# A change to a kernel

A Trainium2 kernel in raw Bass. Each change is traced through the code before it is run; then its result is given, and at the end why.

## The inputs

The reference program's inputs, by name, type and shape:

~~~text
x: float32 [2, 256, 64, 64]
L0_conv_gn_gamma: float32 [256]
L0_conv_gn_beta: float32 [256]
L0_conv_w_qkv: float32 [768, 256]
L0_conv_w_proj: float32 [256, 256]
L0_conv_b_proj: float32 [256]
L1_conv_W: float32 [256, 4]
L1_conv_b: float32 [256]
L2_conv_w1: float32 [64, 256]
L2_conv_bn1_g: float32 [64]
L2_conv_bn1_b: float32 [64]
L2_conv_bn1_m: float32 [64]
L2_conv_bn1_v: float32 [64]
L2_conv_woff: float32 [27, 64, 3, 3]
L2_conv_boff: float32 [27]
L2_conv_w2: float32 [64, 64, 3, 3]
L2_conv_dcn_b: float32 [64]
L2_conv_bn2_g: float32 [64]
L2_conv_bn2_b: float32 [64]
L2_conv_bn2_m: float32 [64]
L2_conv_bn2_v: float32 [64]
L2_conv_w3: float32 [256, 64]
L2_conv_bn3_g: float32 [256]
L2_conv_bn3_b: float32 [256]
L2_conv_bn3_m: float32 [256]
L2_conv_bn3_v: float32 [256]
L3_conv_gn1_g: float32 [256]
L3_conv_gn1_b: float32 [256]
L3_conv_dw1: float32 [256, 1, 7, 7]
L3_conv_pw1: float32 [18, 256, 1, 1]
L3_conv_pwb1: float32 [18]
L3_conv_w1: float32 [256, 256, 3, 3]
L3_conv_b1: float32 [256]
L3_conv_gn2_g: float32 [256]
L3_conv_gn2_b: float32 [256]
L3_conv_dw2: float32 [256, 1, 7, 7]
L3_conv_pw2: float32 [18, 256, 1, 1]
L3_conv_pwb2: float32 [18]
L3_conv_w2: float32 [256, 256, 3, 3]
L3_conv_b2: float32 [256]
~~~

## The kernel

This version passes the check below. Parts that the changes do not touch are left out, as marked.

~~~python
from contextlib import ExitStack
import numpy as np
import concourse.bass as bass
from concourse import mybir
F32, F16, I32 = mybir.dt.float32, mybir.dt.float16, mybir.dt.int32
ALU = mybir.AluOpType
ACT = mybir.ActivationFunctionType
AX = mybir.AxisListType
B, C, H, W = 2, 256, 64, 64
PIX = H * W
CH = C // 128
NT = PIX // 128
NHEAD, D = 4, 64
CB = 64
EPS = 1e-5
CHUNK = 512
NCH = PIX // CHUNK
TY = H + 2
KK = 9
ROWS2, ROWS7 = H + 2, H + 6
O2, O3 = 27, 18
# ... lines 22 to 24 left out
QB = PIX // CHUNK
# ... lines 26 to 29 left out
GN0_G, GN0_B, BN3_G, BN3_B, BN3_M, BN3_V, GN1_G, GN1_B, B1, GN2_G, GN2_B, B2 = range(12)
BN1_G, BN1_B, BN1_M, BN1_V, DCN_B, BN2_G, BN2_B, BN2_M, BN2_V = range(9)
def program(nc, x, wqkv, wproj, pos_l, pos_r, vec, vec64, w1, woff, boff, w2, w3, dw, pw, pwb, wd,
            ident, mean32, mean8, sel2, sel3, base2, base3, out):
    ctx = ExitStack()
    with ctx:
        def sb(name, shape, dt=F32):
            return ctx.enter_context(nc.sbuf_tensor(name, shape, dt))
        def sem(name):
            return ctx.enter_context(nc.semaphore(name))
        table64 = [nc.dram_tensor(f"corners64_{b}", (TY * TY, 4 * CB), F32, kind="Internal").ap() for b in range(B)]
        table256 = [nc.dram_tensor(f"corners256_{b}", (TY * TY, 4 * C), F32, kind="Internal").ap() for b in range(B)]
        between = nc.dram_tensor("between", (128, CH, PIX), F32, kind="Internal").ap()
        resid = [nc.dram_tensor(f"resid{b}", (128, CH, PIX), F32, kind="Internal").ap() for b in range(B)]
        img1 = sb("img1", [128, CH, ROWS7 * W])
        X = img1[:, :, 3 * W:3 * W + PIX]
        wqkv_s = sb("wqkv_s", [128, CH, 3 * C])
        wproj_s = sb("wproj_s", [128, CH, C])
        pos_r_s = sb("pos_r_s", [38, C])
        vec_s = sb("vec_s", [128, 12, CH])
# ... lines 50 to 60 left out
        sel3_s = sb("sel3_s", [7 * O3, 7 + O3])
# ... lines 62 to 82 left out
            def f32(self, *dims, parts=128, dt=F32):
                n = int(np.prod(dims))
                words = n if dt != F16 else n // 2
                view = arena[0:parts, self.at:self.at + words]
                self.at += words
                assert self.at <= ARENA, self.at
                if dt != F32:
                    view = view.bitcast(dt)
                if len(dims) > 1:
                    names = "abcd"[:len(dims)]
                    view = view.rearrange(f"p ({' '.join(names)}) -> p {' '.join(names)}",
                                          **dict(zip(names, dims)))
                return view
# ... lines 96 to 105 left out
        RC = att.f32(CHUNK)
# ... lines 107 to 110 left out
        POSL = [att.f32(2, C, parts=38) for _ in range(2)]
        img0 = Carver().f32(CH, ROWS7 * W)
        IMG = [img0, img1]
        INNER = [im[:, :, 3 * W:3 * W + PIX] for im in IMG]
        side_at = CH * ROWS7 * W
        bot = Carver(side_at)
        HP2 = bot.f32(ROWS2 * W, parts=CB)
        TS2 = [bot.f32(4, CB)]
        T2 = [bot.f32(CHUNK, parts=3 * O2)]
        BASE2 = bot.f32(NT, O2)
        OFF2 = bot.f32(NT, O2)
        NS2 = bot.f32(CHUNK, parts=CB)
        TAPS = NCH * KK
# ... lines 124 to 130 stand in the diff
        TS3 = off.f32(4, C)
        FR3 = shared.f32(NT, O3)
        FL3 = shared.f32(NT, O3)
        W4_3 = off.f32((TAPS + 1) * 16)
        IDX3 = off.f32((TAPS + 3) * 4, dt=I32)
        local_at = max(bot.at, off.at)
# ... lines 137 to 145 left out
        H2 = [one.f32(128, parts=CB) for _ in range(2)]
        TS2.append(passing.f32(4, CB))
        T2.append(passing.f32(CHUNK, parts=3 * O2))
        MASK2 = passing.f32(NT, KK)
        FR2 = passing.f32(NT, O3)
        FL2 = passing.f32(NT, O3)
        CO2 = passing.f32(NT, O3)
        two = Carver(local_at)
        WD = two.f32(KK, CH, C)
        WS3 = two.f32(3, 16)
        IS3 = two.f32(3, 4, dt=I32)
        SAMP = [two.f32(4, C) for _ in range(3)]
# ... lines 158 to 163 stand in the diff
        dve_step = sem("dve_step")
        act_step = sem("act_step")
        pool_step = sem("pool_step")
# ... lines 167 to 195 left out
        x_back = sem("x_back")
        rectified = sem("rectified")
        borders = sem("borders")
# ... lines 199 to 204 stand in the diff
        tp_free = sem("tp_free")
        ts_ready = sem("ts_ready")
        ts_free0 = sem("ts_free0")
        ts_free1 = sem("ts_free1")
        t_ps = sem("t_ps")
        t_ready = sem("t_ready")
        off_ready = sem("off_ready")
# ... lines 212 to 221 left out
        e_free = sem("e_free")
        chain = sem("chain")
        st_ps = sem("st_ps")
        st_ready = sem("st_ready")
        prod_ready = sem("prod_ready")
# ... lines 227 to 232 stand in the diff
        wd_loaded = sem("wd_loaded")
        arrived = sem("arrived")
        go_act = sem("go_act")
# ... lines 236 to 245 left out
        def chunk(n):
            return bass.ds(n * CHUNK, CHUNK)
        units = [("k", 0, c) for c in range(QB)] + [("q", 0, c) for c in range(QB)]
        units += [("qk"[i % 2], 1, i // 2) for i in range(2 * QB)] + [("v", 0, j) for j in range(NT // 2)]
        first = list(range(QB + 2))
# ... lines 251 to 273 left out
        def _(sp):
# ... lines 275 to 303 left out
            for tab, cc in ((table64[0], CB), (table64[1], CB), (table256[0], C), (table256[1], C)):
                rows = tab.rearrange("(y x) c -> y x c", y=TY)
                for yy in (0, H, H + 1):
                    sp.dma_start(tab.rearrange("(y x) c -> y (x c)", y=TY)[yy, :].rearrange("(p f) -> p f", p=128),
                                     ZERO[:, 0:TY * 4 * cc // 128]).then_inc(borders, 16)
                for xx in (0, W, W + 1):
                    sp.dma_start(rows[1:H, xx, :], ZERO[0:H - 1, 0:4 * cc]).then_inc(borders, 16)
                n_borders += 6
            def table_writes(p, n, stage, table, cc):
                sp.wait_ge(ts_ready, 1)
                sp.sem_inc(ts_ready, -1)
                rows = table.rearrange("(y x) (k c) -> y x k c", y=TY, k=4)
                for dy in range(2):
                    for dx in range(2):
                        for r in range(2):
                            dst = rows[bass.ds(8 * n + r + 1 - dy, 4, 2), 1 - dx:1 - dx + W, 2 * dy + dx, :]
                            sp.dma_start(dst.rearrange("y x c -> x y c"),
                                             stage[r * W:(r + 1) * W, :, :]).then_inc(ts_free[p], 16)
# ... lines 322 to 379 left out
            for i in range(4):
                at = slice(i * PIX // 4, (i + 1) * PIX // 4)
                sp.dma_start(INNER[0][:, :, at], between[:, :, at]).then_inc(x_back, 16)
            meet()
            go()
            with sp.Fori(0, NCH // 2) as n2:
                for p in range(2):
                    table_writes(p, 2 * n2 + p, TS2[p], table64[1], CB)
# ... lines 388 to 395 left out
            def keep_residual(b, n):
                sp.wait_ge(rectified, CH * (n + 1))
                sp.dma_start(resid[b][:, :, chunk(n)], INNER[b][:, :, chunk(n)]).then_inc(spilled[0], 16)
            def tables_and_residuals(b, stage, table, cc):
# ... lines 400 to 417 stand in the diff
            go()
            tables_and_residuals(1, TS2[0], table64[0], CB)
            meet()
# ... lines 421 to 427 left out
            tables_and_residuals(0, TS3, table256[1], C)
            meet()
            sp.sem_inc(rectified, -CH * NCH)
            sp.sem_inc(weighted, -NT)
            sp.sem_inc(summed_up, -NT)
            go()
# ... lines 434 to 441 stand in the diff
            sp.sem_inc(evicted, -CH * NCH)
            go()
# ... lines 444 to 451 stand in the diff
            sp.sem_inc(evicted, -CH * NCH)
            go()
            sp.dma_start(WD, wd[1]).then_inc(wd_loaded, 16)
            fetch_residual(1)
            meet()
            go()
# ... lines 458 to 469 stand in the diff
            fetch_residual(0)
            meet()
            go()
            with sp.Fori(0, NCH) as g:
                group_done(0, g)
# ... lines 475 to 480 stand in the diff
        @block.gpsimd
        def _(pool):
            pool.memset(w2_s[:, 4, :], 0.0).then_inc(pool_step, 1)
            pool.wait_ge(pool_step, 1)
            pool.sem_inc(pool_step, -1)
            pool.memset(minus_half[:, :], -0.5).then_inc(pool_step, 1)
            pool.wait_ge(pool_step, 1)
            pool.sem_inc(pool_step, -1)
            pool.memset(ZERO, 0.0).then_inc(pool_step, 1)
            pool.wait_ge(pool_step, 1)
            pool.sem_inc(pool_step, -1)
# ... lines 492 to 502 left out
            for b in range(B):
                inverse_root(grs[:, :])
                for what, value in ((COEF, 0.0), (MSTAT, 0.0), (ONES, 1.0)):
                    pool.memset(what, value).then_inc(pool_step, 1)
                pool.wait_ge(pool_step, 3)
                pool.sem_inc(pool_step, -3)
                for h in range(2):
                    pool.memset(COEF[64 * h:64 * h + 1, :], ROW_COEF).then_inc(pool_step, 1)
                pool.wait_ge(pool_step, 2)
                pool.sem_inc(pool_step, -2)
# ... lines 513 to 530 left out
                for n in range(STEPS):
# ... lines 532 to 535 left out
                    if kc == 1:
                        pool.tensor_tensor(SUMS[u % 2][:, 0, :], P[(n - 1) % 4][:, 0, :], P[n % 4][:, 0, :],
                                           ALU.add).then_inc(sum_a, 2)
                    elif kc > 1:
                        pool.wait_ge(sum_a, n)
                        pool.tensor_tensor(SUMS[u % 2][:, 0, :], SUMS[u % 2][:, 0, :], P[n % 4][:, 0, :],
                                           ALU.add).then_inc(sum_a, 1)
# ... lines 543 to 554 left out
            for at in (0, (H + 1) * W):
                pool.memset(HP2[:, at:at + W], 0.0).then_inc(pool_step, 1)
            for at in (0, (H + 3) * W):
                for im in IMG:
                    pool.memset(im[:, :, at:at + 3 * W], 0.0).then_inc(pool_step, 1)
            pool.memset(IDX2[:, NT:NT + 4, :], 0).then_inc(pool_step, 1)
            pool.wait_ge(pool_step, 7)
            pool.sem_inc(pool_step, -7)
# ... lines 563 to 574 left out
            def gathers256(b):
                with pool.Fori(0, TAPS // 3) as i:
                    for k in range(3):
                        pool.wait_ge(is_ready, 1)
                        pool.sem_inc(is_ready, -1)
                        for t in range(4):
# ... lines 581 to 583 left out
                            pool.indirect_dma_start(
                                G3[4 * k + t].rearrange("p a c -> p (a c)"), None, table256[b],
# ... lines 586 to 588 left out
            meet()
            meet()
# ... lines 591 to 596 stand in the diff
            meet()
            pool.memset(IDX3[:, TAPS * 4:], 0).then_inc(pool_step, 1)
            pool.memset(W4_3[:, TAPS * 16:], 0.0).then_inc(pool_step, 1)
            pool.wait_ge(pool_step, 2)
            pool.sem_inc(pool_step, -2)
# ... lines 602 to 617 left out
        def _(pe):
            mm, tr = nc.tensor.matmul, nc.tensor.transpose
# ... lines 620 to 755 left out
            def offset_conv(table, img, halves, ksize, wts, tbuf, no, sel):
                ko = ksize * no
                def rows(blk, p):
                    first = True
                    for half in range(halves):
                        for ky in range(ksize):
                            last = mm(ps[0:ko, 2 + p, :], wts(half, ky), img(half)[:, bass.ds((8 * blk + ky) * W, CHUNK)],
                                      start=first, stop=(half == halves - 1 and ky == ksize - 1))
                            first = False
                    last.then_inc(t_ps, 1)
                def shifted(p):
                    pe.wait_ge(t_ready, 1)
                    pe.sem_inc(t_ready, -1)
# ... lines 769 to 773 left out
                    last.then_inc(off_ready, 1)
# ... lines 775 to 791 left out
            def table2(n, p):
# ... lines 793 to 796 left out
                for t in range(4):
                    last = tr(ps[:, 1, t * CB:(t + 1) * CB], HP2[:, bass.ds((8 * n + 1) * W + t * 128, 128)],
# ... lines 799 to 804 left out
            def side_shifted(tbuf, ksize, no, sel):
                pe.wait_ge(side_bank, 1)
                pe.sem_inc(side_bank, -1)
                for t in range(4):
# ... lines 809 to 814 stand in the diff
            def side_conv1(n):
                pe.wait_ge(side_bank, 1)
                pe.sem_inc(side_bank, -1)
                for half in range(CH):
                    last = mm(ps[0:CB, 5, :], w1_s[:, half, :], INNER[0][:, half, chunk(n)],
                              start=(half == 0), stop=(half == CH - 1))
                last.then_inc(h1_ready, 1)
            def side_table2():
                pe.wait_ge(stage_ready, 1)
                pe.sem_inc(stage_ready, -1)
                pe.wait_ge(side_bank, 1)
                pe.sem_inc(side_bank, -1)
# ... lines 827 to 829 left out
            def side_rows2(n):
                for ky in range(3):
                    last = mm(ps[0:3 * O2, 4, :], woff_s[:, ky, :], HP2[:, bass.ds((8 * n + ky) * W, CHUNK)],
                              start=(ky == 0), stop=(ky == 2))
                last.then_inc(t_ps, 1)
            def side_table3(part):
# ... lines 836 to 838 left out
                pe.wait_ge(side_bank, 1)
                pe.sem_inc(side_bank, -1)
# ... lines 841 to 846 left out
            def side_rows3(b, n, some):
                for i in some:
                    half, ky = i // 7, i % 7
                    last = mm(ps[0:7 * O3, 4, :], WO[:, half, ky, :], IMG[b][:, half, bass.ds((8 * n + ky) * W, CHUNK)],
                              start=(i == 0), stop=(i == 13))
                    if i == 13:
                        last.then_inc(t_ps, 1)
            def products64(side):
# ... lines 855 to 870 left out
                def mixed(p):
                    for i in range(5):
                        rows = 128 if i < 4 else CB
                        last = mm(ps[0:CB, 2, 0:128], w2_s[0:rows, i, :], SMT2[p][0:rows, i, :],
# ... lines 875 to 878 left out
                    pe.wait_ge(e_free, 1)
                    pe.sem_inc(e_free, -1)
                    for oh in range(CH):
                        last = mm(ps[:, 3, oh * 128:(oh + 1) * 128], w3_s[:, oh * 128:(oh + 1) * 128],
                                  H2[p], start=True, stop=True)
                    last.then_inc(e_ready, 1)
                def beside(n, q, first, ahead, last):
                    if side == 64:
                        if q == 0 and not last:
# ... lines 888 to 894 stand in the diff
                            side_rows2(n)
# ... lines 896 to 906 stand in the diff
                        if not (last and q == 3):
                            summed(4 * n + q + 1, (q + 1) % 4)
                        else:
                            staged_sums()
                        mixed(q % 2)
                if side == 64:
# ... lines 913 to 918 left out
                summed(0, 0, begins=True)
                four(0, first=True)
                with pe.Fori(1, NCH - 2) as n:
                    four(n)
                four(NCH - 2, ahead=False)
                four(NCH - 1, ahead=False, last=True)
                side_shifts_done()
# ... lines 926 to 932 stand in the diff
                        if t % 2 == 0:
                            pe.wait_ge(half_done, 2 * tap + t // 2 + 1 + NG // 2)
# ... lines 935 to 938 left out
                def tap(g, k):
                    if k == 0:
                        pe.wait_ge(evicted, CH * g + CH)
                    for oh in range(CH):
                        for half in range(CH):
                            last = mm(ps[:, 6 + oh, :],
                                      WD[:, k, half, oh * 128:(oh + 1) * 128], ST[k % 3][:, half, :],
                                      start=(k == 0 and half == 0), stop=(k == KK - 1 and half == CH - 1))
                        if k == KK - 1:
                            last.then_inc(o_ready, 1)
                    if k < KK - 1:
                        last.then_inc(st_free, 1)
# ... lines 951 to 954 left out
                        transposes(KK * g + k + 1, (k + 1) % 3)
                    tap(g, k)
# ... lines 957 to 968 stand in the diff
                            beside(g, k, first, last)
                        staged_tap(g, k, last and k == KK - 1)
                if side is not None:
# ... lines 972 to 977 left out
                nine(0, first=True)
                with pe.Fori(1, NCH - 1) as g:
                    nine(g)
# ... lines 981 to 987 stand in the diff
            meet()
            gn_means(mean8_s)
# ... lines 990 to 1008 left out
        def _(act):
            af = nc.scalar.activation
# ... lines 1011 to 1013 left out
            for b in range(B):
                act.wait_ge(scalar_in, 1)
                act.sem_inc(scalar_in, -1)
                af(X[:, 1, :], X[:, 1, :], ACT.Identity, scale=gsc[:, 1:2], bias=gbi[:, 1:2]).then_inc(act_step, 1)
# ... lines 1018 to 1026 left out
                def sums_copy(u):
# ... lines 1028 to 1030 left out
                    af(RC, ps[:, 7, :], ACT.Copy).then_inc(aux_done, 1)
# ... lines 1032 to 1040 left out
                def raw_output(u):
# ... lines 1042 to 1044 left out
                    af(ORAW[u % 2], ps[:, 6, :], ACT.Copy).then_inc(o_done, 1)
                def unit_copy(i):
# ... lines 1047 to 1052 left out
                    af(to, ps[:, i % 4, :], ACT.Copy).then_inc(unit_copied, 1)
# ... lines 1054 to 1079 left out
            for n in range(NCH):
# ... lines 1081 to 1083 left out
                af(HP2[:, (8 * n + 1) * W:(8 * n + 9) * W], ps[half, 0, :], ACT.Relu, scale=bnf1[half, 0:1],
                   bias=bnf1[half, 1:2]).then_inc(stage_ready, 1)
            def side_hidden(n):
# ... lines 1087 to 1089 left out
                af(HP2[:, bass.ds((8 * n + 1) * W, CHUNK)], ps[0:CB, 5, :], ACT.Relu, scale=bnf1[0:CB, 0:1],
                   bias=bnf1[0:CB, 1:2]).then_inc(side_copied, 1)
                act.wait_ge(side_copied, 1)
                act.sem_inc(side_copied, -1)
                act.sem_inc(side_bank, 1)
                act.sem_inc(stage_ready, 1)
            def side_normal(b, n, half):
                at = chunk(n)
                af(NS3[:, half, :], INNER[b][:, half, at], ACT.Relu,
                   scale=gsc[:, half:half + 1], bias=gbi[:, half:half + 1])
                af(INNER[b][:, half, at], INNER[b][:, half, at], ACT.Relu,
                   scale=gsc[:, half:half + 1], bias=gbi[:, half:half + 1]).then_inc(stage_ready, 1)
            def side_copy(to, width, begins, ends):
                act.wait_ge(side_ps, 1)
                act.sem_inc(side_ps, -1)
                if begins:
                    act.wait_ge(ts_free0, 16 * 8)
                    act.sem_inc(ts_free0, -16 * 8)
                af(to.rearrange("p a b -> p (a b)"), ps[:, 5, 0:width], ACT.Copy).then_inc(side_copied, 1)
                act.wait_ge(side_copied, 1)
                act.sem_inc(side_copied, -1)
                act.sem_inc(side_bank, 1)
                if ends:
                    act.sem_inc(ts_ready, 1)
            def side_copy2():
# ... lines 1115 to 1120 stand in the diff
                    act.wait_ge(summed_up, t + NG2 + 1)
                    af(SMT2[p][:, 0:4, :].rearrange("p a b -> p (a b)"), ps[:, 6 * p, :],
                       ACT.Copy).then_inc(smt_ready, 1)
                    af(SMT2[p][0:CB, 4, :], ps[0:CB, 1, 0:128], ACT.Copy).then_inc(smt_ready, 1)
                    af(IS2[:, q, :], IDX2[:, bass.ds(t + 4, 1), :].rearrange("p a k -> p (a k)"), ACT.Copy).then_inc(is_ready, 1)
                def activated(p):
# ... lines 1127 to 1149 stand in the diff
                    side_copy2()
                    side_hidden(1)
                else:
                    for half in range(CH):
                        side_normal(1, 0, half)
                    for part in range(2):
                        side_copy3(part)
# ... lines 1157 to 1163 stand in the diff
                four(NCH - 1, ahead=False, last=True)
            def copies256(b, turn, layer, side):
                def weights(j, k):
                    af(WS3[:, k, :], W4_3[:, bass.ds(j * 16, 16)], ACT.Copy).then_inc(act_step, 1)
                def products(i, k):
                    act.wait_ge(act_step, 1)
                    act.sem_inc(act_step, -1)
                    for h in range(2):
# ... lines 1172 to 1174 left out
                        for t in (2 * h, 2 * h + 1):
                            af(ps[:, h, (t % 2) * C:(t % 2 + 1) * C], G3[4 * k + t][:, 0, :], ACT.Copy,
                                   scale=WS3[:, k, 4 * t:4 * t + 1]).then_inc(prod_ready, 1)
                    weights(3 * i + k + 1, (k + 1) % 3)
                    af(IS3[:, k, :], IDX3[:, bass.ds((3 * i + k + 3) * 4, 4)], ACT.Copy).then_inc(is_ready, 1)
                def staged(k):
                    act.wait_ge(st_ps, 1)
                    act.sem_inc(st_ps, -1)
                    act.wait_ge(st_free, 1)
# ... lines 1184 to 1211 stand in the diff
                    for half in range(CH):
                        side_normal(side, 0, half)
                    for part in range(2):
                        side_copy3(part)
# ... lines 1216 to 1228 stand in the diff
            af(MASK2, OFF2[:, :, O3:O2], ACT.Sigmoid).then_inc(mask_ready, 1)
            meet()
            copies64(64)
            meet()
            af(MASK2, OFF2[:, :, O3:O2], ACT.Sigmoid).then_inc(mask_ready, 1)
# ... lines 1234 to 1249 left out
        def _(dve):
            v = nc.vector
            dve.sem_inc(aol_free, 2)
            dve.sem_inc(side_bank, 1)
# ... lines 1254 to 1257 left out
            dve.sem_inc(e_free, 1)
# ... lines 1259 to 1261 left out
            dve.sem_inc(st_free, 3)
            dve.sem_inc(evicted, CH)
# ... lines 1264 to 1266 left out
            def fold(sc, bi, g, bb, m, var, extra=None):
                v.tensor_scalar(sc, var, EPS, None, ALU.add).then_inc(dve_step, 1)
# ... lines 1269 to 1283 left out
                else:
# ... lines 1285 to 1290 left out
                    v.tensor_tensor(bi, bi, bb, ALU.add).then_inc(dve_step, 1)
# ... lines 1292 to 1299 left out
            def group_stats(src, parts):
                for c in range(8):
                    if c % 2 == 0:
                        dve.wait_ge(parts[c // 2], 16)
                        dve.sem_inc(parts[c // 2], -16)
# ... lines 1305 to 1309 left out
            def group_norm(gamma, beta):
# ... lines 1311 to 1318 left out
                v.tensor_tensor(mv[:, :, 1], mv[:, :, 1], gsq[:, :], ALU.add).then_inc(dve_step, 1)
# ... lines 1320 to 1333 left out
                v.tensor_scalar(grs[:, :], gvar[:, :], EPS, None, ALU.add).then_inc(dve_step, 1)
# ... lines 1335 to 1339 left out
                v.tensor_tensor(gsc[:, :], grs[:, :], vec_s[:, gamma, :], ALU.mult).then_inc(dve_step, 1)
# ... lines 1341 to 1345 left out
                v.tensor_tensor(gbi[:, :], vec_s[:, beta, :], gtm[:, :], ALU.subtract).then_inc(dve_step, 1)
                dve.wait_ge(dve_step, 1)
                dve.sem_inc(dve_step, -1)
            def table_and_offsets(stage, pv, off, base, ksize, tbuf, sel, no):
# ... lines 1350 to 1359 left out
                def block(blk, p):
                    dve.wait_ge(t_ps, 1)
                    dve.sem_inc(t_ps, -1)
# ... lines 1363 to 1367 left out
                    for i, kx in enumerate(others):
# ... lines 1369 to 1371 left out
                        v.scalar_tensor_tensor(rows[:, :, to], moved[:, :, at], sel[:, kx:kx + 1], rows[:, :, to],
                                               op0=ALU.mult, op1=ALU.add).then_inc(
# ... lines 1374 to 1376 left out
                    dve.wait_ge(off_ready, 1)
                    dve.sem_inc(off_ready, -1)
                    v.tensor_tensor(off.rearrange("p a b -> p (a b)")[:, at], ps[:, 6 + p, 0:4 * no],
                                        base.rearrange("p a b -> p (a b)")[:, at], ALU.add).then_inc(off_free, 1)
# ... lines 1381 to 1388 left out
            def corners(off, co, fr, fl, w4, idx, sorted_by, mask=None):
                v.tensor_scalar(co, off[:, :, 0:O3], 0.0, float(H + 1), ALU.max, ALU.min).then_inc(dve_step, 1)
# ... lines 1391 to 1411 left out
                v.scalar_tensor_tensor(co[:, :, 0:KK], fl2[:, :, :, 0], float(TY), fl2[:, :, :, 1],
                                            op0=ALU.mult, op1=ALU.add).then_inc(dve_step, 1)
# ... lines 1414 to 1418 left out
                v.tensor_scalar(co, fr, -1.0, 1.0, ALU.mult, ALU.add).then_inc(dve_step, 1)
# ... lines 1420 to 1440 left out
            for b in range(B):
# ... lines 1442 to 1444 left out
                v.tensor_scalar(X[:, 0, :], X[:, 0, :], gsc[:, 0:1], gbi[:, 0:1], ALU.mult, ALU.add).then_inc(dve_step, 1)
# ... lines 1446 to 1468 left out
                def add_b(n):
# ... lines 1470 to 1475 left out
                    if kc == 1:
                        v.tensor_tensor(SUMS[u % 2][:, 1, :], P[(n - 1) % 4][:, 1, :], P[n % 4][:, 1, :],
                                        ALU.add).then_inc(sum_b, 2)
                    else:
                        dve.wait_ge(sum_b, n)
                        v.tensor_tensor(SUMS[u % 2][:, 1, :], SUMS[u % 2][:, 1, :], P[n % 4][:, 1, :],
                                        ALU.add).then_inc(sum_b, 1)
# ... lines 1483 to 1508 left out
                with dve.Fori(0, NCH // 2) as n2:
                    for p in range(2):
                        for oh in range(CH):
# ... lines 1512 to 1516 left out
                            v.tensor_tensor(X[:, oh, at], ps[:, 2 * p + oh, :], X[:, oh, at], ALU.add).then_inc(projected, 1)
# ... lines 1518 to 1524 left out
            def bias_base(base, bias):
                dve.wait_ge(base_loaded, 16)
                dve.sem_inc(base_loaded, -16)
                v.tensor_tensor(base, base, bias.unsqueeze(1).to_broadcast([128, NT, bias.shape[1]]), ALU.add).then_inc(dve_step, 1)
# ... lines 1529 to 1545 left out
            def side_shifts(ksize, tbuf, sel, no):
                dve.wait_ge(t_ps, 1)
                dve.sem_inc(t_ps, -1)
                moved = ps[0:ksize * no, 4, :].rearrange("q (y x) -> q y x", x=W)
                rows = tbuf.rearrange("q (y x) -> q y x", x=W)
                mid = ksize // 2
                v.tensor_scalar(rows, moved, sel[:, mid:mid + 1], None, ALU.mult).then_inc(chain, 1)
                others = [kx for kx in range(ksize) if kx != mid]
                for i, kx in enumerate(others):
                    dve.wait_ge(chain, i + 1)
                    to = slice(max(0, mid - kx), W - max(0, kx - mid))
                    at = slice(max(0, kx - mid), W - max(0, mid - kx))
                    v.scalar_tensor_tensor(rows[:, :, to], moved[:, :, at], sel[:, kx:kx + 1], rows[:, :, to],
                                           op0=ALU.mult, op1=ALU.add).then_inc(
                                               chain if kx < ksize - 1 else t_ready, 1)
                dve.sem_inc(chain, -(ksize - 1))
            def side_offsets(n, off, base, no):
                at = bass.ds(n * 4 * no, 4 * no)
                dve.wait_ge(off_ready, 1)
                dve.sem_inc(off_ready, -1)
                v.tensor_tensor(off.rearrange("p a b -> p (a b)")[:, at], ps[:, 5, 0:4 * no],
# ... lines 1567 to 1574 stand in the diff
                side_offsets(n, OFF3, BASE3, O3)
            def sums64(b, turn0, side):
                def weigh(t, turn, q):
                    w = ps[:, 7, q * KK * 4:(q + 1) * KK * 4]
                    v.tensor_copy(w, W4_2.rearrange("p a k c -> p (a k c)")[:, bass.ds(t * KK * 4, KK * 4)]).then_inc(dve_step, 1)
                    dve.wait_ge(dve_step, 1)
                    dve.sem_inc(dve_step, -1)
                    dve.wait_ge(summed_up, t + 1)
                    dve.wait_ge(g2_ready[q], (turn + 1 + turn0 * (NT // NG2)) * 16 * KK)
                    dve.sem_inc(gathers_seen, 1)
                    v.tensor_tensor(PR2[q].rearrange("p q (k c) -> p k q c", k=KK),
                                    G2[q].rearrange("p k (q c) -> p k q c", q=4),
                                    w.rearrange("p (k q) -> p k q", q=4).unsqueeze(3).to_broadcast([128, KK, 4, CB]),
                                    ALU.mult).then_inc(weighted, 1)
                def residual(t):
# ... lines 1590 to 1592 left out
                    for oh in range(CH):
                        last = v.scalar_tensor_tensor(INNER[b][:, oh, at], ps[:, 3, oh * 128:(oh + 1) * 128],
                                                      bn3s[:, oh:oh + 1], INNER[b][:, oh, at], op0=ALU.mult, op1=ALU.add)
                    last.then_inc(e_free, 1)
                def rectify(n):
                    for half in range(CH):
                        at = chunk(n)
                        v.tensor_scalar(INNER[b][:, half, at], INNER[b][:, half, at], bn3b[:, half:half + 1], 0.0,
                                        ALU.add, ALU.max).then_inc(rectified, 1)
                def statistics(n):
                    dve.wait_ge(rectified, CH * n + CH)
                    for half in range(CH):
                        last = v.bn_stats(bnst[:, half, bass.ds(n, 1), :].rearrange("p a b -> p (a b)"),
                                          INNER[b][:, half, chunk(n)])
                    return last
                def beside(n, q, first):
                    if first:
                        return
                    if q == 1:
# ... lines 1612 to 1649 stand in the diff
                    for corner in range(1, 4):
                        for t in (2 * h, 2 * h + 1):
                            acc = ps[:, h, (t % 2) * C:(t % 2 + 1) * C]
                            if corner > 1:
                                dve.wait_ge(chain, 2 * (corner - 2) + t % 2 + 1)
                            last = v.scalar_tensor_tensor(SAMP[k][:, t, :] if corner == 3 else acc,
                                                          G3[4 * k + t][:, corner, :],
                                                          WS3[:, k, 4 * t + corner:4 * t + corner + 1], acc,
                                                          op0=ALU.mult, op1=ALU.add)
# ... lines 1659 to 1662 left out
                def statistics(g):
                    dve.wait_ge(evicted, CH * g + 2 * CH)
                    for half in range(CH):
                        last = v.bn_stats(bnst[:, half, bass.ds(g, 1), :].rearrange("p a b -> p (a b)"),
                                          INNER[b][:, half, chunk(g)])
                    return last
                def residual_back():
                    dve.wait_ge(x_back, 64)
                    dve.sem_inc(x_back, -64)
# ... lines 1672 to 1698 stand in the diff
            bias_base(BASE2, boff_s[:, :])
            meet()
# ... lines 1701 to 1741 left out
        for kx in range(ks):
# ... lines 1743 to 1754 left out
    at = np.arange(C)[None, :] * NPOS + np.arange(NPOS)[:, None]
# ... lines 1756 to 1799 left out
~~~

## The check

Each version is built for the chip and then run in the instruction-level simulator with its race detector on. The run must end, and the outputs must be finite and agree with the reference within bounds. A version can fail by a data race, a semaphore race, a deadlock, NaN or inf, wrong values, a read of memory that it has not written, or a refusal by the build. The simulator fills memory that was never written with NaN and refuses most reads of bytes that still belong to an earlier tile. The race detector takes semaphore waits and drains, with what follows from them, as order. Queue order serves between TensorE's matmuls and transposes, except in the row-tile case below; on another engine it does not order a compute instruction's write after an earlier compute instruction's read, whatever the distance. It also counts as data races, when nothing orders them, two engines on one PSUM bank and 32-partition quadrant, reads included; two matmuls from different row tiles of one tiling mode into one bank and quadrant; and two Pool instructions in which different Q7 cores both read or both write the same 16 partitions, the cores being counted from each operand's start partition. A wait on an engine's compute instruction covers its earlier compute instructions. Most reads of SBUF or PSUM bytes last written under another tensor's name are refused, padding included.

## Change 1, to the kernel above

~~~diff
--- before.py
+++ after.py
@@ -124,7 +124,9 @@
         off = Carver(side_at)
         WO = off.f32(CH, 7, 7 * O3)
         BASE3 = off.f32(NT, O3)
-        T3 = [off.f32(CHUNK, parts=7 * O3)]
+        WP = W + 6
+        T3 = off.f32(CHUNK, parts=7 * O3)
+        TP3 = off.f32(8 * WP, parts=7 * O3)
         OFF3 = off.f32(NT, O3)
         shared = Carver(off.at)
         NS3 = off.f32(CH, CHUNK)
@@ -158,6 +160,7 @@
         ST = [two.f32(CH, CHUNK) for _ in range(3)]
         NG = 12
         G3 = [two.f32(4, C) for _ in range(NG)]
+        OUTS = wqkv_s[:, :, 0:CHUNK]
         ZERO = Carver(att.at).f32(4 * C)
         ps = ctx.enter_context(nc.psum_tensor("ps", [128, 8, CHUNK], F32))
         loaded = sem("loaded")
@@ -199,6 +202,8 @@
         side_ps = sem("side_ps")
         side_bank = sem("side_bank")
         side_copied = sem("side_copied")
+        rows_copied = sem("rows_copied")
+        shifted_in = sem("shifted_in")
         h1_ready = sem("h1_ready")
         stage_ready = sem("stage_ready")
         tp_ready = sem("tp_ready")
@@ -227,6 +232,7 @@
         half_done = sem("half_done")
         st_free = sem("st_free")
         o_ready = sem("o_ready")
+        finished = sem("finished")
         evicted = sem("evicted")
         fo_sent = sem("fo_sent")
         bnf1_sent = sem("bnf1_sent")
@@ -400,18 +406,29 @@
                 table_writes(0, 0, stage, table, cc)
                 with sp.Fori(0, NCH - 1) as n:
                     table_writes(0, n + 1, stage, table, cc)
+                    if cc == C:
+                        column_shifts()
                     keep_residual(b, n)
+                if cc == C:
+                    column_shifts()
                 keep_residual(b, NCH - 1)
                 sp.wait_ge(ts_free[0], 16 * 8)
                 sp.wait_ge(spilled[0], 16 * NCH)
                 sp.sem_inc(spilled[0], -16 * NCH)
+            def column_shifts():
+                sp.wait_ge(rows_copied, 1)
+                sp.sem_inc(rows_copied, -1)
+                for kx in range(7):
+                    at = slice(kx * O3, (kx + 1) * O3)
+                    sp.dma_start(T3[at, :].rearrange("q (y x) -> q y x", x=W),
+                                 TP3[at, :].rearrange("q (y x) -> q y x", x=WP)[:, :, kx:kx + W]).then_inc(shifted_in, 16)
             def fetch_residual(b):
                 for i in range(4):
                     at = slice(i * PIX // 4, (i + 1) * PIX // 4)
                     sp.dma_start(INNER[b][:, :, at], resid[b][:, :, at]).then_inc(x_back, 16)
             def group_done(b, g):
                 for oh in range(CH):
-                    sp.wait_ge(evicted, CH * g + oh + CH + 1)
+                    sp.wait_ge(finished, CH * g + oh + 1)
                     sp.dma_start(out[b:b + 1, oh * 128:(oh + 1) * 128, chunk(g)]
                                      .rearrange("o p n -> p (o n)"), INNER[b][:, oh, chunk(g)]).then_inc(fo_sent, 16)
             meet()
@@ -434,8 +451,11 @@
             sp.dma_start(WD, wd[0]).then_inc(wd_loaded, 16)
             meet()
             go()
-            with sp.Fori(0, NCH) as n:
-                table_writes(0, n, TS3, table256[0], C)
+            table_writes(0, 0, TS3, table256[0], C)
+            with sp.Fori(0, NCH - 1) as n:
+                table_writes(0, n + 1, TS3, table256[0], C)
+                column_shifts()
+            column_shifts()
             sp.wait_ge(ts_free[0], 16 * 8)
             meet()
             sp.sem_inc(half_done, -2 * TAPS)
@@ -444,8 +464,11 @@
             sp.dma_start(BASE3, base3).then_inc(base_loaded, 16)
             meet()
             go()
-            with sp.Fori(0, NCH) as n:
-                table_writes(0, n, TS3, table256[1], C)
+            table_writes(0, 0, TS3, table256[1], C)
+            with sp.Fori(0, NCH - 1) as n:
+                table_writes(0, n + 1, TS3, table256[1], C)
+                column_shifts()
+            column_shifts()
             sp.wait_ge(ts_free[0], 16 * 8)
             meet()
             sp.sem_inc(half_done, -2 * TAPS)
@@ -458,12 +481,15 @@
             table_writes(0, 0, TS3, table256[0], C)
             with sp.Fori(0, NCH - 1) as g:
                 table_writes(0, g + 1, TS3, table256[0], C)
+                column_shifts()
                 group_done(1, g)
+            column_shifts()
             group_done(1, NCH - 1)
             sp.wait_ge(ts_free[0], 16 * 8)
             sp.wait_ge(fo_sent, 16 * NCH * CH)
             sp.sem_inc(fo_sent, -16 * NCH * CH)
             meet()
+            sp.sem_inc(finished, -CH * NCH)
             sp.sem_inc(half_done, -2 * TAPS)
             sp.sem_inc(evicted, -CH * NCH)
             go()
@@ -475,6 +501,7 @@
             sp.wait_ge(fo_sent, 16 * NCH * CH)
             sp.sem_inc(fo_sent, -16 * NCH * CH)
             meet()
+            sp.sem_inc(finished, -CH * NCH)
             sp.sem_inc(half_done, -2 * TAPS)
             sp.sem_inc(evicted, -CH * NCH)
             go()
@@ -591,6 +618,9 @@
             meet()
             gathers64(1)
             meet()
+            pool.memset(TP3, 0.0).then_inc(pool_step, 1)
+            pool.wait_ge(pool_step, 1)
+            pool.sem_inc(pool_step, -1)
             inverse_root(grs[:, :])
             meet()
             gathers64(0)
@@ -809,6 +839,15 @@
                     last = mm(ps[:, 5, t * no:(t + 1) * no], tbuf[:, t * 128:(t + 1) * 128],
                               sel[:, ksize:ksize + no], start=True, stop=True)
                 last.then_inc(off_ready, 1)
+            def side_shifted3():
+                pe.wait_ge(shifted_in, 16 * 7)
+                pe.sem_inc(shifted_in, -16 * 7)
+                pe.wait_ge(side_bank, 1)
+                pe.sem_inc(side_bank, -1)
+                for t in range(4):
+                    last = mm(ps[:, 5, t * O3:(t + 1) * O3], T3[:, t * 128:(t + 1) * 128],
+                              sel3_s[:, 7:7 + O3], start=True, stop=True)
+                last.then_inc(off_ready, 1)
             def side_shifts_done():
                 pe.wait_ge(t_ready, 1)
                 pe.sem_inc(t_ready, -1)
@@ -888,7 +927,7 @@
                             side_table2()
                         if q == 1 and ahead:
                             side_conv1(n + 2)
-                        if q == 2:
+                        if q == (1 if last else 2):
                             if not first:
                                 side_shifts_done()
                                 side_shifted(T2[0], 3, O2, sel2_s)
@@ -896,11 +935,12 @@
                     else:
                         if q < 2 and not last:
                             side_table3(q)
-                        if q == 2 and not first:
+                        at = 1 if last else 2
+                        if q == at and not first:
                             side_shifts_done()
-                            side_shifted(T3[0], 7, O3, sel3_s)
-                        if q >= 2:
-                            side_rows3(1, n, range(7 * (q - 2), 7 * (q - 1)))
+                            side_shifted3()
+                        if at <= q < at + 2:
+                            side_rows3(1, n, range(7 * (q - at), 7 * (q - at + 1)))
                 def four(n, first=False, ahead=True, last=False):
                     for q in range(4):
                         beside(n, q, first, ahead, last)
@@ -926,7 +966,7 @@
                 if side == 64:
                     side_shifted(T2[0], 3, O2, sel2_s)
                 else:
-                    side_shifted(T3[0], 7, O3, sel3_s)
+                    side_shifted3()
             def products256(side, new_weights=False):
                 def transposes(tap, k):
                     for t in range(4):
@@ -957,12 +997,13 @@
                 def beside(n, k, first, last):
                     if k < 2 and not last:
                         side_table3(k)
-                    if k == 2 and not first:
+                    at = 1 if last else 2
+                    if k == at and not first:
                         side_shifts_done()
-                    if k == 4 and not first:
-                        side_shifted(T3[0], 7, O3, sel3_s)
-                    if k >= 2:
-                        side_rows3(side, n, range(2 * (k - 2), 2 * (k - 1)))
+                    if k == 6 and not first:
+                        side_shifted3()
+                    if at <= k < at + 7:
+                        side_rows3(side, n, range(2 * (k - at), 2 * (k - at + 1)))
                 def nine(g, first=False, last=False):
                     for k in range(KK):
                         if side is not None:
@@ -981,7 +1022,7 @@
                 nine(NCH - 1, last=True)
                 if side is not None:
                     side_shifts_done()
-                    side_shifted(T3[0], 7, O3, sel3_s)
+                    side_shifted3()
             meet()
             meet()
             products64(64)
@@ -1115,6 +1156,15 @@
                 side_copy(TS2[0], 4 * CB, True, True)
             def side_copy3(part):
                 side_copy(TS3[:, 2 * part:2 * part + 2, :], 2 * C, part == 0, part == 1)
+            def side_rows_copy():
+                act.wait_ge(t_ps, 1)
+                act.sem_inc(t_ps, -1)
+                af(TP3.rearrange("q (y x) -> q y x", x=WP)[:, :, 3:3 + W],
+                   ps[0:7 * O3, 4, :].rearrange("q (y x) -> q y x", x=W), ACT.Copy).then_inc(side_copied, 1)
+                act.wait_ge(side_copied, 1)
+                act.sem_inc(side_copied, -1)
+                act.sem_inc(t_ready, 1)
+                act.sem_inc(rows_copied, 1)
             def copies64(side):
                 def staged2(t, q):
                     p = q % 2
@@ -1127,23 +1177,27 @@
                     act.wait_ge(d_ready, 1)
                     act.sem_inc(d_ready, -1)
                     af(H2[p], ps[0:CB, 2, 0:128], ACT.Relu, scale=bnf[:, 2:3], bias=bnf[:, 3:4]).then_inc(h2_ready, 1)
-                def beside(n, q, ahead, last):
+                def beside(n, q, first, ahead, last):
                     if side == 64:
                         if q == 0 and not last:
                             side_copy2()
                         if q == 1 and ahead:
                             side_hidden(n + 2)
                     else:
+                        if q == 0 and not first:
+                            side_rows_copy()
+                        if q == 2 and last:
+                            side_rows_copy()
                         if q < 2 and not last:
                             side_copy3(q)
                         if q >= 2 and ahead:
                             side_normal(1, n + 2, q - 2)
-                def four(n, ahead=True, last=False):
+                def four(n, first=False, ahead=True, last=False):
                     for q in range(4):
                         if not (last and q == 3):
                             staged2(4 * n + q + 1, (q + 1) % 4)
                         activated(q % 2)
-                        beside(n, q, ahead, last)
+                        beside(n, q, first, ahead, last)
                 af(IS2.rearrange("p a k -> p (a k)"), IDX2[:, 0:4, :].rearrange("p a k -> p (a k)"), ACT.Copy).then_inc(is_ready, 4)
                 if side == 64:
                     side_hidden(0)
@@ -1157,7 +1211,7 @@
                     for half in range(CH):
                         side_normal(1, 1, half)
                 staged2(0, 0)
-                four(0)
+                four(0, first=True)
                 with act.Fori(1, NCH - 2) as n:
                     four(n)
                 four(NCH - 2, ahead=False)
@@ -1184,28 +1238,36 @@
                     act.sem_inc(st_free, -1)
                     for half in range(CH):
                         af(ST[k][:, half, :], ps[:, 2 + half, :], ACT.Copy).then_inc(st_ready, 1)
-                def output(g):
+                def output(g, begins=False):
                     for oh in range(CH):
                         act.wait_ge(o_ready, 1)
                         act.sem_inc(o_ready, -1)
                         if oh == CH - 1:
                             act.sem_inc(st_free, 1)
-                        af(INNER[b][:, oh, chunk(g)], ps[:, 6 + oh, :], ACT.Identity,
-                                bias=vec_s[:, B1, oh:oh + 1]).then_inc(evicted, 1)
-                def beside(n, k, ahead, last):
+                        if layer == 0:
+                            af(INNER[b][:, oh, chunk(g)], ps[:, 6 + oh, :], ACT.Identity,
+                               bias=vec_s[:, B1, oh:oh + 1]).then_inc(evicted, 1)
+                        else:
+                            if not begins:
+                                act.wait_ge(finished, CH * g + oh - CH + 1)
+                            af(OUTS[:, oh, :], ps[:, 6 + oh, :], ACT.Identity,
+                               bias=vec_s[:, B2, oh:oh + 1]).then_inc(evicted, 1)
+                def beside(n, k, first, ahead, last):
+                    if k == 1 and not first:
+                        side_rows_copy()
                     if 2 <= k <= 3 and not last:
                         side_copy3(k - 2)
                     if 5 <= k <= 6 and ahead:
                         side_normal(side, n + 2, k - 5)
-                def nine(g, first=False, ahead=True, last=False):
+                def nine(g, first=False, second=False, ahead=True, last=False):
                     for k in range(KK):
                         products(3 * g + k // 3, k % 3)
                         if k > 0 or not first:
                             staged((k - 1) % 3)
-                        if k == 1 and not first and layer == 0:
-                            output(g - 1)
+                        if k == 1 and not first:
+                            output(g - 1, second)
                         if side is not None:
-                            beside(g, k, ahead, last)
+                            beside(g, k, first, ahead, last)
                 weights(0, 0)
                 af(IS3.rearrange("p a t -> p (a t)"), IDX3[:, 0:12], ACT.Copy).then_inc(is_ready, 3)
                 if side is not None:
@@ -1216,13 +1278,15 @@
                     for half in range(CH):
                         side_normal(side, 1, half)
                 nine(0, first=True)
-                with act.Fori(1, NCH - 2) as g:
+                nine(1, second=True)
+                with act.Fori(2, NCH - 2) as g:
                     nine(g)
                 nine(NCH - 2, ahead=False)
                 nine(NCH - 1, ahead=False, last=True)
                 staged(2)
-                if layer == 0:
-                    output(NCH - 1)
+                output(NCH - 1)
+                if side is not None:
+                    side_rows_copy()
                 act.wait_ge(act_step, 1)
                 act.sem_inc(act_step, -1)
             meet()
@@ -1567,8 +1631,6 @@
                                 base.rearrange("p a b -> p (a b)")[:, at], ALU.add).then_inc(side_bank, 1)
             def side_shifts2():
                 side_shifts(3, T2[0], sel2_s, O2)
-            def side_shifts3():
-                side_shifts(7, T3[0], sel3_s, O3)
             def side_offsets2(n):
                 side_offsets(n, OFF2, BASE2, O2)
             def side_offsets3(n):
@@ -1612,38 +1674,35 @@
                         rectify(n - 1)
                     if q == 3:
                         statistics(n - 1)
-                    if q == 0:
-                        (side_shifts2 if side == 64 else side_shifts3)()
-                    if q == 2:
+                    if q == 0 and side == 64:
+                        side_shifts2()
+                    if q == (2 if side == 64 else 3):
                         (side_offsets2 if side == 64 else side_offsets3)(n - 1)
                 def four(n, first=False, last=False):
                     for q in range(4):
-                        if not last or q == 0:
-                            weigh(4 * n + q + 3, n + (q + 3) // 4, (q + 3) % 4)
+                        if not last or q < 2:
+                            weigh(4 * n + q + 2, n + (q + 2) // 4, (q + 2) % 4)
                         residual(4 * n + q)
                         beside(n, q, first)
-                for q in range(3):
+                        if last and q == 2 and side == 64:
+                            side_shifts2()
+                for q in range(2):
                     weigh(q, 0, q)
                 four(0, first=True)
                 with dve.Fori(1, NCH - 1) as n:
                     four(n)
                 four(NCH - 1, last=True)
-                (side_shifts2 if side == 64 else side_shifts3)()
                 (side_offsets2 if side == 64 else side_offsets3)(NCH - 1)
                 rectify(NCH - 1)
                 statistics(NCH - 1).then_inc(dve_step, 1)
                 dve.wait_ge(dve_step, 1)
                 dve.sem_inc(dve_step, -1)
             def sums256(b, layer, side):
-                def output(g):
+                def finish(g):
                     for oh in range(CH):
-                        dve.wait_ge(o_ready, 1)
-                        dve.sem_inc(o_ready, -1)
-                        if oh == CH - 1:
-                            dve.sem_inc(st_free, 1)
-                        v.scalar_tensor_tensor(INNER[b][:, oh, chunk(g)], ps[:, 6 + oh, :],
-                                               vec_s[:, B2, oh:oh + 1], INNER[b][:, oh, chunk(g)],
-                                               op0=ALU.add, op1=ALU.add).then_inc(evicted, 1)
+                        dve.wait_ge(evicted, CH * g + oh + CH + 1)
+                        v.tensor_tensor(INNER[b][:, oh, chunk(g)], OUTS[:, oh, :], INNER[b][:, oh, chunk(g)],
+                                        ALU.add).then_inc(finished, 1)
                 def sampled(k, h):
                     dve.wait_ge(prod_ready, 2)
                     dve.sem_inc(prod_ready, -2)
@@ -1672,27 +1731,23 @@
                 def nine(g, first=False):
                     for k in range(KK):
                         sampled(k % 3, 0)
-                        if k == 1 and not first and layer == 1:
-                            output(g - 1)
                         sampled(k % 3, 1)
+                        if k == 4 and not first and layer == 1:
+                            finish(g - 1)
                         if k == 4 and not first and layer == 0:
                             statistics(g - 1)
-                        if side is not None and not first:
-                            if k == 1:
-                                side_shifts3()
-                            if k == 7:
-                                side_offsets3(g - 1)
+                        if side is not None and not first and k == 8:
+                            side_offsets3(g - 1)
                 nine(0, first=True)
                 if layer == 1:
                     residual_back()
                 with dve.Fori(1, NCH) as g:
                     nine(g)
+                if side is not None:
+                    side_offsets3(NCH - 1)
                 if layer == 1:
-                    output(NCH - 1)
-                if side is not None:
-                    side_shifts3()
-                    side_offsets3(NCH - 1)
-                if layer == 0:
+                    finish(NCH - 1)
+                else:
                     statistics(NCH - 1).then_inc(dve_step, 1)
                     dve.wait_ge(dve_step, 1)
                     dve.sem_inc(dve_step, -1)
~~~

### Trace

1. The diff, hunk by hunk.
- `T3` becomes a single view. `TP3` (126 partitions, 8*70 = 560 words) is added in `off`.
- `OUTS = wqkv_s[:, :, 0:CHUNK]`. New semaphores are `rows_copied`, `shifted_in` and `finished`.
- SP: `column_shifts` issues seven DMAs from TP3 to T3 and is called in every 256 side phase. `group_done` waits on `finished`, which is cleared in two places.
- Pool: a memset of TP3 after `gathers64(1)`.
- PE: `side_shifted3` appears, bank 4 work in the last group moves one step earlier, and the 256 loop uses k == 6.
- ACT: `side_rows_copy` copies bank 4 to TP3. `output` now runs for both layers, layer 1 into OUTS.
- DVE: `side_shifts3` is removed, `weigh` runs two ahead instead of three, `side_shifts2` moves into the last `four`, and `finish` replaces `output`.

2. Space and legality. `off` before TP3 is 1764 + 576 + 512 = 2852 words, so TP3 holds words 2852 to 3411 past `side_at`. Growth of `off` is 2240 bytes per partition. ARENA's definition is left out, so no total can be formed. TP3 is SBUF, written by ACT and by Pool, both legal. OUTS takes 512 of 768 columns, which fits.

3. Does the TP3 memset hit live bytes? HP2 covers words 0 to 4223 there and is used in the side-64 phase. Pool runs `gathers64(1)`, `meet()`, then the memset, and PE and ACT reach that `meet()` after `products64(64)` and `copies64(64)`. The body of `meet` is left out, but it is the phase barrier. Padding columns 0..2 and 67..69 are zeroed, and ACT writes only `3:3 + W`, so no unwritten word is read.

4. Shift arithmetic. Group kx of T3 reads padded columns kx to kx+63, which are source columns x+kx-3. The removed code had `mid = 3` and `at` starting at kx-3, the same shift with zero edges. kx = 6 ends at column 70, the width, so it stays in bounds.

5. T3, TP3 and bank 4 ordering. PE `side_shifted3` waits `shifted_in` for 7*16 = 112 and subtracts it. The next seven DMAs need `rows_copied`, which needs `t_ps` from the next `side_rows3`, issued after that wait and those T3 matmuls. A wait on an engine's compute instruction covers its earlier compute instructions, so T3 and TP3 are safe to rewrite. Bank 4 is rewritten only after `side_shifts_done`, which takes `t_ready` from ACT. These close.

6. Counts. In the 64-product phase with side 256, ACT copies rows at q == 0 for n = 1..7 and at q == 2 of the last: 8. SP shifts 7 + 1 = 8. In the 256 loops ACT copies at k == 1 for g = 1..7 plus one at the end, again 8, against 7 + 1 on SP. PE's row matmuls are 2*7 = 14 in both forms. The last `four` has PE at q = 1 and 2, and ACT's copy at q = 2 follows `activated`, whose `mixed(0)` PE issues after that `beside`. No cycle.

7. Layer 1 output. `output(g)` waits `finished >= 2g + oh - 1`, the same half of `finish(g-1)`; `finish(g-1)` sits at k == 4 of nine(g) and `output(g)` at k == 1 of nine(g+1). g = 0 skips the wait through `second=True`. `finish(g)` waits `evicted >= 2g + oh + 3`, consistent with the initial CH. It closes.

8. `weigh` two ahead. The prologue does t = 0, 1. `four(n)` does 4n+q+2, and the last does t = 30, 31 at q = 0, 1. Of the `weigh` calls, PE's `summed(t+1)` needs none later than `weigh(t+1)`, already issued before `residual(t)`. No deadlock appears. The w slot in bank 7 is rewritten at t+4, and the `dve_step` wait inside `weigh(t+3)` covers the multiply of t. It closes.

9. What else did the removed or moved DVE instructions order? `rectify` is printed whole and contains no wait:
`v.tensor_scalar(INNER[b][:, half, at], INNER[b][:, half, at], bn3b..., 0.0, ALU.add, ALU.max).then_inc(rectified, 1)`.
It reads what `residual` wrote with `last.then_inc(e_free, 1)`. In a middle trip `residual(4n-1)` is followed by the `weigh` calls of q = 0 and 1, whose `dve.wait_ge(dve_step, 1)` covers it before `rectify(n-1)`. At the end of the old version, `side_shifts` followed `residual(31)`, and its first `dve.wait_ge(chain, i + 1)` waited on an instruction issued after `residual(31)`. That was the order for `rectify(7)`.

10. The new tail in the side-64 phase, last `four` (n = 7):
- q = 0: weigh(30), residual(28), side_shifts2 for block 6.
- q = 1: weigh(31), residual(29), rectify(6).
- q = 2: no weigh, residual(30), side_offsets2(6), side_shifts2 for block 7, whose chain waits cover residual(30).
- q = 3: no weigh, residual(31), statistics(6). Its wait, `rectified >= 14`, is met by rectify(6), issued before residual(31).
- Then `side_offsets2(7)` and `rectify(7)`.
`side_offsets2(7)` waits only `off_ready`, and its add increments `side_bank`, on which DVE does not wait. So no DVE self-wait covers residual(31).

11. Could `off_ready` carry the order through PE? PE's final `side_shifted` waits `t_ready`, given by side_shifts2 at q = 2, and `side_bank`, given by side_offsets2(6) at q = 2. Both precede residual(31). PE takes `e_free` inside `mixed`; with one initial token, `mixed(31)` takes the one of residual(30). The token of residual(31) is taken by nobody before `rectify(7)`. Lines 1590 to 1592 stand before residual's instructions and cannot wait for them. No transitive path exists.

12. Do the bytes overlap? residual(31) writes the last 128 pixels of each half of INNER[1], and rectify(7) reads and writes chunk 7, pixels 3584 to 4095. They overlap. The Trainium skill (VectorE page) says the DRAIN does not make a same-engine read-after-write safe and that AWS's compiler treats it as needing a semaphore. An intervening operation helped on the chip, but the detector counts waits and drains only.

13. The side-256 phase of `sums64` repeats it: `side_shifts3` is gone, `side_offsets3(6)` after residual(31) has no self-wait, and `side_offsets3(7)` waits `off_ready`. PE's final `side_shifted3` needs `side_bank` from `side_offsets3(6)`, which is issued after residual(31) and increments on completion. That wait does cover residual(31), so this phase closes. The side-64 phase stays open.

14. Weighing. The TP3 path, the counts and the `finished` handshake hold. The open pair is residual(31) against rectify(7) on DVE in the first `sums64` phase, unordered on every schedule and reached before any of the new TP3 code. The forecast is a data race on INNER[1]; the main doubt is the unseen ARENA total.

Verdict before the run: it fails with a data race (chance of passing: 10 in 100).

### Result

The version failed with a data race.

~~~text
RaceCondition: Single-core race (core 0)
READ(img1) without proper synchronization with prior op WRITE(img1) which is DVE instruction #2773, but this READ is only synchronized with DVE instructions through #2772.
Prior Instruction I-40439 : DVE TensorScalarPtr out=[dt.float32@img1_set+4160:[[8960, 128], [1, 128]]] in=[dt.float32@ps_set+1536:[[4096, 128], [1, 128]], dt.float32@bn3s_set:[[2, 128], [1, 1]], dt.float32@img1_set+4160:[[8960, 128], [1, 128]]] op0=AluOpType.mult reverse0=False op1=AluOpType.add reverse1=False apply_transpose=False is_tensor_scalar_addr=False is_scalar_tensor_tensor=True is_tensor_tensor_scan=False negate_second_output=False 
Current Instruction I-40447 : DVE TensorScalarPtr out=[dt.float32@img1_set+3776:[[8960, 128], [1, 512]]] in=[dt.float32@img1_set+3776:[[8960, 128], [1, 512]], dt.float32@bn3b_set:[[2, 128], [1, 1]], 0] op0=AluOpType.add reverse0=False op1=AluOpType.max reverse1=False apply_transpose=False is_tensor_scalar_addr=False is_scalar_tensor_tensor=False is_tensor_tensor_scan=False negate_second_output=False  update:S[rectified]++1
~~~

## Trying a fix

Steps 10 to 12 found it: #2773, at img1+4160, is half 0 of `residual(31)`; the unordered read at 3776 is `rectify(7)`. A DVE self-wait must come between. `statistics(6)`, issued after `residual(31)`, can carry it and leaves the earlier `side_shifts2` in place.

~~~diff
--- before.py
+++ after.py
@@ -1674,5 +1674,7 @@
                         rectify(n - 1)
                     if q == 3:
-                        statistics(n - 1)
+                        statistics(n - 1).then_inc(dve_step, 1)
+                        dve.wait_ge(dve_step, 1)
+                        dve.sem_inc(dve_step, -1)
                     if q == 0 and side == 64:
                         side_shifts2()
~~~

In the last group the wait on the second `bn_stats` covers both instructions of `residual(31)`, so `rectify(7)` follows them. `dve_step` is zero there, because `weigh` always takes its own increment back, and the wait needs no other engine, so no cycle arises. The first fault stopped the run before the `TP3`, `column_shifts` and `finish` code; that path closes by count, but left-out lines leave some doubt. Chance of passing: 83 in 100.

The patched version passed the check.

The run confirms that the self-wait on the second `bn_stats` orders `residual(31)` before `rectify(7)`, and that the rest passes the check; it was not run on a chip. The fault is cured with more order than needed: the wait stands at n = 1 to 7 in both `sums64` phases, 14 times, where one was open. A wait directly before `rectify(NCH - 1)` would confine it to the tail. The try's "A DVE self-wait must come between" asks too much: a path of waits through another engine serves as well, as `side_bank` and `off_ready` give it in the side-256 phase.

## Why change 1 failed

The rule comes from the check: outside TensorE, queue order does not order a read after an earlier write. The Trainium skill's VectorE page says that the DRAIN does not make such a read safe, and that AWS's compiler treats it as needing a semaphore. Before the change the `chain` waits of the closing `side_shifts2` stood between the two.

On a chip the skill's measurements found one intervening DVE operation enough. Here the other residual half, two `bn_stats` and an add intervene, so harm is unlikely (not run).

The trace in hindsight. Steps 9 to 12 decided it and hold.

Step 4 is false in "`at` starting at kx-3": the code has `max(0, kx - mid)`, so it starts at 0 for kx below 3. The shift conclusion stands.

Step 13 is false in "The side-256 phase of `sums64` repeats it": `side_offsets3(6)` follows `residual(31)` and feeds the final `side_shifted3`, as that step itself then finds.

Step 3 rested on the left-out body of `meet`, and step 2 left the ARENA total open. The patched version settles for the check that the space, the TP3 path and the `finished` handshake hold.

To carry over. When a block with self-waits is moved ahead of an instruction on the same queue of an engine other than TensorE, list the later accesses that conflict with that instruction's reads and writes. Find for each a wait, direct or through another engine, or an explicit drain, that still covers it, the last loop trip included.
